# A change to a kernel

A Trainium2 kernel in raw Bass for eight cores. Each change is traced through the code before it is run; then its result is given, and at the end why.

## The inputs

From the reference program:

~~~python
kernel_name = 'mk_xattn_seq_d4_seqx_r8_eb9bf3'
~~~

The reference program's inputs, by name, type and shape, before any split over the cores:

~~~text
x: float32 [8, 100, 256]
ctx_1024: float32 [8, 1444, 128]
pos_1xS: int32 [1, 100]
mask_BxS2_bk0: bool [8, 1444]
mask_BxS_ik0: int32 [8, 100]
L0_xattn_ln_q_g: float32 [256]
L0_xattn_ln_q_b: float32 [256]
L0_xattn_Wq: float32 [256, 1024]
L0_xattn_Wkv: float32 [128, 2048]
L0_xattn_Wo: float32 [1024, 256]
L0_xattn_attn_gate: float32 [1]
L0_xattn_ln_ff_g: float32 [256]
L0_xattn_ln_ff_b: float32 [256]
L0_xattn_W1: float32 [256, 1024]
L0_xattn_W2: float32 [1024, 256]
L0_xattn_ff_gate: float32 [1]
L1_xattn_ln_in_w: float32 [256]
L1_xattn_ln_post_attn_w: float32 [256]
L1_xattn_ln_post_cross_w: float32 [256]
L1_xattn_v_qkv: float32 [256, 768]
L1_xattn_l_qkv: float32 [256, 768]
L1_xattn_v_dense: float32 [256, 256]
L1_xattn_l_dense: float32 [256, 256]
L1_xattn_cq_w: float32 [256, 128]
L1_xattn_ckv_w: float32 [128, 256]
L1_xattn_cdense_w: float32 [128, 256]
L1_xattn_v_gate: float32 [256, 688]
L1_xattn_v_up: float32 [256, 688]
L1_xattn_v_down: float32 [688, 256]
L1_xattn_l_gate: float32 [256, 688]
L1_xattn_l_up: float32 [256, 688]
L1_xattn_l_down: float32 [688, 256]
L2_xattn_W_mem: float32 [256, 128]
L2_xattn_W_gate: float32 [256, 512]
L2_xattn_b_gate: float32 [256]
L2_xattn_norm_w: float32 [256]
L3_xattn_W_mem: float32 [256, 128]
L3_xattn_W_gate: float32 [256, 512]
L3_xattn_b_gate: float32 [256]
L3_xattn_norm_w: float32 [256]
~~~

## The kernel

This version passes the check below. Parts that the changes do not touch are left out, as marked.

~~~python
import numpy as np
import concourse.bass as bass
from concourse import mybir
from contextlib import ExitStack
FP32 = mybir.dt.float32
FP32R = mybir.dt.float32r
U8 = mybir.dt.uint8
I32 = mybir.dt.int32
ALU = mybir.AluOpType
ACT = mybir.ActivationFunctionType
AX = mybir.AxisListType
CORES = 8
P = 128
S, D = 100, 256
C = D // P
SK, DM = 1444, 128
HEADS = 16
DH0 = 64
F0 = HEADS * DH0
M0 = F0 // P
HD1, CHD1 = 16, 8
FF1 = 688
FC1 = -(-FF1 // P)
BIG = 3.0e38
CAUSAL = 1.0e30
FMAX = 3.4e38
CHUNKS, FULL = 12, 10
TAIL = (SK - FULL * P) // 2
assert FULL * P + 2 * TAIL == SK
PIECES = [(0, 512), (512, 1024), (1024, SK)]
NP = len(PIECES)
def chunk_rows(c):
    return P if c < FULL else TAIL
def chunk_start(c):
    return c * P if c < FULL else FULL * P + (c - FULL) * TAIL
BLOCKS = [(P, 0, 4), (P, 4, 8), (P, 8, FULL), (TAIL, FULL, CHUNKS)]
UNITS0 = [[P] * 4, [P] * 3, [P] * 3, [P, P, HEADS * S - 12 * P]]
QUADS = 4
ROUNDS = HEADS // QUADS
HQ = P // QUADS
EARLY = (3, 2, 9)
RING = 3
FILL0 = (-1, -1, -1, 0, 1, 3, 5, 6, 7)
TILES1 = ROUNDS * CHUNKS
CVW = 2 * HQ - 2 * CHD1
AHEAD1 = CHUNKS + 3
STEP1 = 4
RING1 = 2 * STEP1
WIDE1 = 27
REST_SLOT = 2 * QUADS - 1
MAX_ROW = 3 * CHD1
FULL1 = QUADS * S // P
REST1 = QUADS * S - FULL1 * P
ROWS1 = [(0, u) for u in range(FULL1 + 1)] + [(None, FULL1)] + [(r, u) for r in range(1, ROUNDS) for u in range(FULL1)]
PIECES1 = NP * len(ROWS1)
LAST1 = [NP * (FULL1 + 1) - 1] + [NP * (FULL1 + 2 + r * FULL1) - 1 for r in range(1, ROUNDS)]
QP = 4
GU = [[0, 1, 2], [3, 4], [5]]
VEC = {n: k for k, n in enumerate(
    ["ln_q_g", "ln_q_b", "ln_ff_g", "ln_ff_b", "ln_in", "ln_cross", "ln_post", "n2", "n3", "b2", "b3"])}
SIGNS = 2 * len(VEC)
NVEC = SIGNS + 3 + ROUNDS
VAR_BANK = [1, 1, 1, 1, 7, 4, 4]
TOKEN_COL = {2: 0, 5: 1}
def build_layers(nc, ins, out):
    ctx = ExitStack()
    with ctx:
        def sb(name, shape, dt=FP32):
            return ctx.enter_context(nc.sbuf_tensor(name, shape, dt))
        def sem(name):
            return ctx.enter_context(nc.semaphore(name))
# ... lines 72 to 87 left out
        hmask4 = sb("hmask4", [P, QUADS])
# ... lines 89 to 92 left out
        negmin3 = sb("negmin3", [P, 8, NP])
# ... lines 94 to 106 left out
        qr = sb("qr", [P, 2, HEADS * S], FP32R)
# ... lines 108 to 117 left out
        wmem = sb("wmem", [P, 2, C, DM])
        wmemT = sb("wmemT", [P, 2, D])
        wgate = sb("wgate", [P, 2, 4, D])
        ps = ctx.enter_context(nc.psum_tensor("ps", [P, 8, 512], FP32))
        thi, tlo = split[:, 0:SK], split[:, SK:2 * SK]
        nhi, nlo = (split[:, 2 * SK + n * CHUNKS * DM:2 * SK + (n + 1) * CHUNKS * DM]
                    .rearrange("p (c d) -> p c d", c=CHUNKS) for n in range(2))
        kst = split[:, 0:ROUNDS * SK].rearrange("p (r k) -> p r k", r=ROUNDS)
        khi, klo = bias[:, :].bitcast(FP32R), early[:, 0:SK].bitcast(FP32R)
        qbd = outT[:, :].rearrange("p (m i t) -> p m i t", m=M0, i=2)
        qhi, qlo = qr[:, 0, :], qr[:, 1, :]
        qz = qr[:, 0, :].rearrange("p (r g q) -> p r g q", r=ROUNDS, g=QUADS)
        qrest = qr[:, 1, 1024:1024 + (ROUNDS - 1) * HQ * (ROUNDS - 1)].rearrange("p (r c) -> p r c", r=ROUNDS - 1)
        qf = qr[:, 0, :].rearrange("p (r c) -> p r c", r=ROUNDS)
        pthi, ptlo = pt[:, :, 0, :], pt[:, :, 1, :]
        unused = big8[:, :, :].rearrange("p m t -> p (m t)")[:, 0:3 * D].rearrange("p (n d) -> p n d", n=3)
        mask_u8 = wide[:, 6, 0:SK // 4].bitcast(U8)
        wq = early[:, 0:2048].rearrange("p (c n) -> p c n", c=C)
        wk0 = early[:, 2048:3072].rearrange("p (c n) -> p c n", c=M0)
        wv0 = early[:, 3072:4096]
        wo = early[:, 4096:6144].rearrange("p (c n) -> p c n", c=M0)
        w1 = early[:, 6144:8192].rearrange("p (c n) -> p c n", c=C)
        w2 = early[:, 8192:10240].rearrange("p (c n) -> p c n", c=M0)
        wgu = early[:, 0:5504].rearrange("p (g e c n) -> p g e c n", g=2, e=2, c=C)
        wdown = early[:, 5504:8576].rearrange("p (e c n) -> p e c n", e=2, c=FC1)
# ... lines 143 to 165 left out
        negs = diag[:, :, :].rearrange("p u k -> p (u k)").rearrange("p (n c) -> p n c", c=HQ)
        cqs = rbc[:, 0:ROUNDS * S]
        qsgn = big8[:, 0:4, :].rearrange("p r q -> p (r q)")
        qfin = big8[:, 4:8, :]
# ... lines 170 to 179 left out
        def vcol(name, c):
            return vec[:, 2 * VEC[name] + c:2 * VEC[name] + c + 1]
        token_of = vec[0:S, SIGNS:SIGNS + 1]
        q_lo_rows, q_sign = (vec[:, SIGNS + n:SIGNS + n + 1] for n in range(1, 3))
        def round_rows(r):
            return vec[:, SIGNS + 3 + r:SIGNS + 4 + r]
# ... lines 186 to 194 left out
        DENSE = ["q0", "o0", "f1", "f2", "qk", "rt", "vt", "d1", "cq", "cd", "gu", "dn",
# ... lines 196 to 199 left out
        ATT = ["q_mm", "q_hi", "q_lo", "t_hi", "t_lo", "n_hi", "n_lo", "bias", "s_mm", "s_neg", "nmax", "p_exp", "rden",
               "t_mm", "pt_hi", "pt_lo", "pv_mm", "rb_mm", "rb_sb", "o_ev", "c_mm", "c_ev"]
        A0 = {n: sem(f"a0_{n}") for n in ATT}
        A1 = {n: sem(f"a1_{n}") for n in ["q_z", "q_p", "s_mm", "smax", "nmax", "neg_t", "st_mm", "p_exp", "pv_mm",
                                          "pv_cp", "u_ok", "den_mm", "o_ev", "made"]}
# ... lines 205 to 211 left out
        AM = {l: {n: sem(f"a{l}_{n}") for n in ["s_mm", "nmax", "p_exp", "rden", "t_mm", "pt_a", "pt_v",
# ... lines 213 to 215 left out
        def wait(eng, s, n):
            if n > 0:
                eng.wait_ge(s, n)
        def unit_index(g, u):
            return sum(len(x_) for x_ in UNITS0[:g]) + u
        def unit_col(g, u):
            return P * unit_index(g, u)
        def slot0(g, u):
            return 4 * (g % 2) + u
        def plan0(k):
            if k == 0:
                pieces = [(1, u, j) for u in range(len(UNITS0[1])) for j in range(NP)]
                return list(zip(FILL0, pieces))
            if k == len(UNITS0) - 1:
                return []
            pieces = [(k + 1, u, j) for u in range(len(UNITS0[k + 1])) for j in range(NP)]
            n = len(pieces)
            return [(m * 8 // n, it) for m, it in enumerate(pieces)]
        EXPS = [4, 8, 9, 10]
        EXP_LAG = 1
        C0_STEP = 6
        RDEN0, RB0, COSSIN = 1, 8, 4
        def piece1(n):
            return *ROWS1[n // NP], n % NP
        def slot1(n):
            r, u = ROWS1[n // NP]
            return REST_SLOT if r is None else QUADS * (r % 2) + u
        def bank1(t):
            return 3 + t % RING if t < WIDE1 else (3 + t - WIDE1) % (2 * RING)
        STEPS1 = TILES1 // STEP1
        def pieces_by(t):
            return min(PIECES1, AHEAD1 + t + 1 + min(1, max(t, 0) // 4))
        def pieces1(t):
            return range(pieces_by(t - 1), pieces_by(t))
        NEG_STEP = {}
# ... lines 251 to 255 left out
        def _(sp):
            def ld(dst, src, s):
                sp.dma_start(dst, src).then_inc(load[s], 16)
# ... lines 259 to 293 left out
            def stack(r, n, part):
                for g in range(QUADS):
                    row, of = HQ * g + n * CHD1, HQ * g + r * CHD1
                    ld(kst[row:row + CHD1, r, :].bitcast(FP32), part[of:of + CHD1, :].bitcast(FP32), f"kst{r}")
            sp.wait_ge(k_one, 1)
            sp.wait_ge(k_hi, NP)
            stack(0, 0, khi)
            stack(0, 2, khi)
            sp.wait_ge(k_fin, NP)
            stack(0, 1, klo)
            for r in range(1, ROUNDS):
# ... lines 305 to 307 left out
            for r in range(ROUNDS):
                sp.wait_ge(load[f"kst{r}"], 16 * 3 * QUADS)
            for g in range(2):
                for e in range(2):
# ... lines 312 to 320 left out
        def _(pe):
            def mean():
                pe.wait_ge(load["x"], 16)
                pe.wait_ge(consts, 1)
                for c in range(C):
                    last = pe.matmul(ps[:, 0, 0:S], avg[:, :], x[:, c, :], start=c == 0, stop=c == C - 1)
                last.then_inc(mean_mm, 1)
            def var(n):
                pe.wait_ge(squared, n + 1)
                for c in range(C):
                    last = pe.matmul(ps[:, VAR_BANK[n], 0:S], avg[:, :], xn[:, c, :], start=c == 0, stop=c == C - 1)
                if n in TOKEN_COL:
                    for c in range(C):
                        last = pe.matmul(ps[0:S, VAR_BANK[n], P:P + 1], xn[:, c, :], avg[:, 0:1],
                                         start=c == 0, stop=c == C - 1)
                last.then_inc(var_mm, 1)
            def dense(dst, ops):
                for n, (w, v) in enumerate(ops):
                    last = pe.matmul(dst, w, v, start=n == 0, stop=n == len(ops) - 1)
                return last
            def k_piece(j):
                k0, k1 = PIECES[j]
                if j == 0:
                    pe.wait_ge(load["l1att"], 64)
                    pe.wait_ge(A0["s_neg"], NP * 13)
                pe.matmul(ps[:, j, 0:k1 - k0], wck[:, :], rawT[:, k0:k1], start=True, stop=True).then_inc(k_mm, 1)
            def cv_tile(t):
                if t == 2:
                    pe.wait_ge(fold_ok, 1)
                for c in range(4 * t, 4 * t + 4):
                    last = pe.matmul(ps[0:chunk_rows(c), 6 + t % 2, (c % 4) * DM:(c % 4 + 1) * DM],
                                     rawT[:, chunk_start(c):chunk_start(c) + chunk_rows(c)], wcv[:, :],
                                     start=True, stop=True)
                last.then_inc(cv_mm, 1)
            def keep_warm(n, bank):
                for _ in range(n):
                    pe.matmul(ps[:, bank, :], qlo[:, 0:P], qlo[:, 0:512], start=True, stop=True)
            def start_clock(n):
                for _ in range(n):
                    pe.matmul(ps[:, 7, 0:P], avg[:, :], ones[:, :], start=True, stop=True)
# ... lines 361 to 384 left out
            def s0_piece(g, u, j):
# ... lines 386 to 390 left out
                if n < NP:
                    pe.wait_ge(a["t_lo"], n + 1)
                wait(pe, a["s_neg"], n - NP + 1)
                dst = ps[0:m, j, 0:k1 - k0]
                for i, (w, v) in enumerate([(qhi, thi), (qhi, tlo), (qlo, thi)]):
                    last = pe.matmul(dst, w[:, col:col + m], v[:, k0:k1], start=i == 0, stop=i == 2)
                last.then_inc(a["s_mm"], 1)
            def t0_tile(k, c):
                tt = k * CHUNKS + c
                if c == 0:
                    pe.wait_ge(a["p_exp"], unit_index(k, len(UNITS0[k]) - 1) + 1)
                wait(pe, a["pt_lo"], tt - RING + 1)
                for u in range(len(UNITS0[k])):
                    last = pe.transpose(ps[0:chunk_rows(c), 3 + tt % RING, u * P:(u + 1) * P],
                                        wide[:, slot0(k, u), chunk_start(c):chunk_start(c) + chunk_rows(c)],
                                        ident[:, :])
                last.then_inc(a["t_mm"], 1)
            def pv0_tile(k, c):
                tt, kr, w = k * CHUNKS + c, chunk_rows(c), sum(UNITS0[k])
                for n, block_ in enumerate(BLOCKS):
                    if k == 0 and c == block_[1]:
                        pe.wait_ge(a["n_lo"], n + 1)
                if c == 0:
                    wait(pe, a["o_ev"], k)
                pe.wait_ge(a["pt_lo"], tt + 1)
                for i, (lh, rh) in enumerate([(nhi, pthi), (nhi, ptlo), (nlo, pthi)]):
                    last = pe.matmul(ps[:, 6, 0:w], lh[0:kr, c, :], rh[0:kr, tt % RING, 0:w],
                                     start=c == 0 and i == 0, stop=c == CHUNKS - 1 and i == 2)
                last.then_inc(a["pv_mm"], 1)
            def rb0(k):
                s = slot0(k, 0)
                pe.wait_ge(a["rden"], k + 1)
                wait(pe, a["rb_sb"], k)
                if k == 0:
                    pe.wait_ge(cossin_ok, 1)
                for u, rows in enumerate(UNITS0[k]):
                    last = pe.transpose(ps[:, 7, u * P:u * P + rows],
                                        rdn[0:rows, s + u:s + u + 1].to_broadcast([rows, P]), ident[0:rows, 0:rows])
                last.then_inc(a["rb_mm"], 1)
            def c0_heads(ns):
                for h in ns:
                    r, p_ = DH0 * (h % 2), h // 2
                    last = pe.matmul(ps[r:r + DH0, p_ // 4, (p_ % 4) * S:(p_ % 4 + 1) * S],
                                     wv0[:, h * DH0:(h + 1) * DH0], outT[:, h * S:(h + 1) * S], start=True, stop=True)
                return last
# ... lines 436 to 439 left out
            for k in range(len(UNITS0)):
# ... lines 441 to 443 left out
                for s in range(CHUNKS + 2):
# ... lines 445 to 460 left out
                    if k == len(UNITS0) - 1 and s == C0_STEP:
                        pe.wait_ge(load["wv0"], 32)
                        pe.wait_ge(a["o_ev"], k)
                        pe.wait_ge(k_fin, NP)
                        c0_heads(range(8)).then_inc(a["c_mm"], 1)
                        c0_heads(range(8, 12)).then_inc(a["c_mm"], 1)
            def o0_rows(first, end):
                for m in range(C):
                    for p_ in range(first, end):
                        last = pe.matmul(ps[:, 4 + m, 0:S], wo[:, p_, m * P:(m + 1) * P], big8[:, p_, :],
                                         start=p_ == 0, stop=p_ == M0 - 1)
                return last
# ... lines 473 to 502 left out
            cv_tile(1)
            def experts(w, c0, c1):
                return [(w[:, e, c, c0:c1], xe[:, e, c, :]) for e in range(2) for c in range(C)]
            var(2)
# ... lines 507 to 532 left out
            for n in range(4):
                pe.wait_ge(kbd_ok if n < 2 else kbd_p, n % 2 + 1)
                pe.matmul(ps[0:S, n, 0:4 * S], qk[:, n // 2, :], kbd[:, 4 * n:4 * n + 4, :], start=False, stop=True)\
                  .then_inc(sa_s, 1)
# ... lines 537 to 569 left out
                if r == 0:
                    last.then_inc(mm["cq"], 1)
                    var(3)
            last.then_inc(mm["cq"], 1)
            b = A1
            def s1_piece(n):
                r, u, j = piece1(n)
                k0, k1 = PIECES[j]
                if n == 0:
                    pe.wait_ge(b["q_z"], 1)
                    pe.wait_ge(load["kst0"], 16 * 3 * QUADS)
                elif r is None and j == 0:
                    pe.wait_ge(b["q_p"], 1 + 2 * ROUNDS)
                    for q in range(1, ROUNDS):
                        pe.wait_ge(load[f"kst{q}"], 16 * 3 * QUADS)
                wait(pe, b["smax"], n - NP + 1)
                if r is None:
                    for q in range(1, ROUNDS):
                        last = pe.matmul(ps[0:HQ * (ROUNDS - 1), j, 0:k1 - k0], qrest[:, q - 1, :], kst[:, q, k0:k1],
                                         start=q == 1, stop=q == ROUNDS - 1)
                else:
                    c0, c1 = u * P, min((u + 1) * P, QUADS * S)
                    last = pe.matmul(ps[0:c1 - c0, j, 0:k1 - k0], qf[:, r, c0:c1], kst[:, r, k0:k1], start=True, stop=True)
                last.then_inc(b["s_mm"], 1)
            def neg1_rows(first, count):
                for i in range(count):
                    last = pe.transpose(ps[0:HQ, 7, i * P:(i + 1) * P], negs[:, first + i, :], ident[:, :])
                last.then_inc(b["neg_t"], 1)
            def neg1(r):
                pe.wait_ge(b["nmax"], 1 if r == 0 else r + 2)
                if r == 0:
                    pe.wait_ge(fold_ok, 2)
                neg1_rows(0 if r == 0 else FULL1 + 2 + (r - 1) * FULL1, FULL1 + 1 if r == 0 else FULL1)
            def neg1_rest():
                pe.wait_ge(b["nmax"], 2)
                neg1_rows(FULL1 + 1, 1)
            def st1_tile(t):
                r, c = divmod(t, CHUNKS)
                kr, ks = chunk_rows(c), chunk_start(c)
                if c == 0:
                    pe.wait_ge(b["q_z"], 3 if r == 0 else r + 4)
                if t < WIDE1 + RING:
                    wait(pe, b["p_exp"], t - RING + 1)
                elif t < WIDE1 + 2 * RING:
                    pe.wait_ge(b["smax"], PIECES1)
                else:
                    pe.wait_ge(b["p_exp"], t - 2 * RING + 1)
                pe.matmul(ps[0:kr, bank1(t), 0:QUADS * S], kst[:, r, ks:ks + kr],
                          qz[:, r, :, :].rearrange("p g q -> p (g q)"), start=True, stop=True).then_inc(b["st_mm"], 1)
            def pv1_tile(t):
                r, c = divmod(t, CHUNKS)
                kr, w = chunk_rows(c), HQ // 2 * (r // 2)
                if t == 0:
# ... lines 623 to 628 left out
                    last = pe.matmul(ps[HQ * g:HQ * (g + 1), 6, 0:S], cvx[0:kr, c, g, w:w + HQ],
                                     pt32[0:kr, t % RING1, g * S:(g + 1) * S], start=c == 0, stop=c == CHUNKS - 1)
                last.then_inc(b["pv_mm"], 1)
            def den1(r):
                pe.wait_ge(b["pv_cp"], r + 1)
                pe.matmul(ps[:, 7, 0:S], densel[:, r, :], csum[:, r, :], start=r == 0, stop=r == ROUNDS - 1)\
                  .then_inc(b["den_mm"], 1)
            keep_warm(3, 3)
            cv_tile(2)
            for n in range(CHUNKS):
                s1_piece(n)
                keep_warm(1, 3)
            for n in range(CHUNKS, AHEAD1 - 1):
                s1_piece(n)
            neg1(0)
            s1_piece(AHEAD1 - 1)
            for p_ in range(STEPS1 + 1):
                if p_ < STEPS1:
                    for i in range(STEP1):
                        t = STEP1 * p_ + i
                        st1_tile(t)
                        for n in pieces1(t):
                            s1_piece(n)
                        if i == STEP1 - 2 and p_ == 0:
                            neg1_rest()
                        if i == STEP1 - 2 and p_ in NEG_STEP:
                            neg1(NEG_STEP[p_])
                if p_ > 0:
                    for t in range(STEP1 * (p_ - 1), STEP1 * p_):
                        pv1_tile(t)
                if p_ == STEPS1 - 2:
                    for r in range(ROUNDS - 1):
                        den1(r)
            den1(ROUNDS - 1)
            keep_warm(3, 5)
            pe.wait_ge(b["o_ev"], 1)
            for m in range(C):
# ... lines 666 to 672 left out
            def gu_batch(i):
                for g in range(2):
                    for m in GU[i]:
                        rows = min(P, FF1 - m * P)
                        k = (m - GU[i][0]) * S
                        last = dense(ps[0:rows, 2 * i + g, k:k + S],
                                     [(wgu[:, g, e, c, m * P:m * P + rows], xe[:, e, c, :])
                                      for e in range(2) for c in range(C)])
                    last.then_inc(mm["gu"], 1)
            def down_batch(i):
                pe.wait_ge(gu_v, i + 1)
                for c in GU[i]:
                    rows = min(P, FF1 - c * P)
                    for m in range(C):
                        for e in range(2):
                            last = pe.matmul(ps[:, 6 + m, 0:S], wdown[0:rows, e, c, m * P:(m + 1) * P],
                                             hexp[0:rows, e, c, :], start=c == 0 and e == 0,
                                             stop=c == FC1 - 1 and e == 1)
                return last
# ... lines 692 to 697 left out
            for l in (2, 3):
# ... lines 699 to 708 left out
                def gate_x(m):
                    for n in range(C):
                        pe.matmul(ps[:, 5 + 2 * m, 0:S], wgate[:, l - 2, n, m * P:(m + 1) * P], x[:, n, :],
                                  start=n == 0, stop=False)
# ... lines 713 to 717 left out
                for j, (k0, k1) in enumerate(PIECES):
                    pe.matmul(ps[0:S, j, 0:k1 - k0], qm, rawT[:, k0:k1], start=True, stop=True).then_inc(a_["s_mm"], 1)
                if l == 3:
                    pe.wait_ge(norm_ok, 2 * 3)
                    gate_x(0)
                gate_x(1)
                def transposes(j):
                    pe.wait_ge(a_["p_exp"], j + 1)
                    for c in range(4 * j, 4 * j + 4):
                        kr, ks = chunk_rows(c), chunk_start(c)
                        bank = 3 + j if j < 2 else 2 if c < FULL else 1
                        last = pe.transpose(ps[0:kr, bank, (c % 4) * S:(c % 4 + 1) * S], probs[:, ks:ks + kr],
                                            ident[0:S, 0:S])
                    last.then_inc(a_["t_mm"], 1)
                def pv(c0, c1):
                    for c in range(c0, c1):
                        kr = chunk_rows(c)
                        last = pe.matmul(ps[:, 6, 0:S], rawn[0:kr, c, :], ptm[0:kr, c * S:(c + 1) * S],
                                         start=c == 0, stop=c == CHUNKS - 1)
                    return last
# ... lines 738 to 762 left out
        def _(act):
            tables = [0]
            def table(func):
                act.activation(warm[:, tables[0]:tables[0] + 1], eps5[:, 0:1], func)
                tables[0] += 1
            def norm(n, then, centre=False, token=None):
                if centre:
                    act.wait_ge(centred, n + 1)
# ... lines 771 to 789 left out
            def k_hi_piece(j):
                k0, k1 = PIECES[j]
                act.wait_ge(k_mm, j + 1)
                act.activation(khi[:, k0:k1], ps[:, j, 0:k1 - k0], ACT.Copy).then_inc(k_hi, 1)
            def cv_out(t):
                act.wait_ge(cv_mm, t + 1)
                if t == 0:
                    act.wait_ge(A1["made"], 1)
                n = HQ // 2
                for k, (rows, c0, c1) in enumerate([(P, 0, 4)] if t < 2 else [(P, 0, 2), (TAIL, 2, 4)]):
                    bank = ps[0:rows, 6 + t % 2, :].rearrange("p (c g s d) -> p c g s d", c=4, g=QUADS, s=2)
                    for side in range(2):
                        last = act.activation(cvx[0:rows, 4 * t + c0:4 * t + c1, :, side * HQ:side * HQ + n],
                                              bank[:, c0:c1, :, side, :], ACT.Copy)
                    last.then_inc(cv_ok, 1)
# ... lines 805 to 814 left out
            def t0_hi(j):
                k0, k1 = PIECES[j]
                act.activation(thi[:, k0:k1], rawT[:, k0:k1], ACT.Copy).then_inc(a["t_hi"], 1)
            def q0_hi(xq):
                act.wait_ge(a["q_mm"], xq + 1)
                act.activation(qhi[:, 4 * S * xq:4 * S * (xq + 1)], ps[:, 4 + xq, 0:4 * S], ACT.Copy).then_inc(a["q_hi"], 1)
# ... lines 821 to 827 left out
            def p0_exp(g, u):
                s, m = slot0(g, u), UNITS0[g][u]
                act.wait_ge(a["nmax"], unit_index(g, u) + 1)
                act.activation(wide[0:m, s, :], wide[0:m, s, :], ACT.Exp, bias=negmax[0:m, s:s + 1], scale=-1.0,
                               accum_out=den[0:m, s:s + 1]).then_inc(a["p_exp"], 1)
            def pt0_hi(k, c):
                tt, kr, w = k * CHUNKS + c, chunk_rows(c), sum(UNITS0[k])
                wait(act, a["pv_mm"], tt - RING + 1)
                act.wait_ge(a["t_mm"], tt + 1)
                act.activation(pthi[0:kr, tt % RING, 0:w], ps[0:kr, 3 + tt % RING, 0:w], ACT.Copy).then_inc(a["pt_hi"], 1)
            def rb0_out(k):
                w = sum(UNITS0[k])
                wait(act, a["o_ev"], k)
                act.wait_ge(a["rb_mm"], k + 1)
                act.activation(rbc[:, 0:w], ps[:, 7, 0:w], ACT.Copy).then_inc(a["rb_sb"], 1)
            def c0_out(n, first, end):
                act.wait_ge(a["c_mm"], n)
                act.activation(big8[:, first:end, :], ps[:, first // 4, first % 4 * S:(first % 4 + end - first) * S]
                               .rearrange("p (m t) -> p m t", t=S), ACT.Copy).then_inc(a["c_ev"], 1)
# ... lines 847 to 919 left out
            def p1_exp(t):
                kr = chunk_rows(t % CHUNKS)
                wait(act, b["pv_mm"], t - RING1 + 1)
                act.wait_ge(b["st_mm"], t + 1)
                act.activation(pt32[0:kr, t % RING1, 0:QUADS * S], ps[0:kr, bank1(t), 0:QUADS * S], ACT.Exp)\
                   .then_inc(b["p_exp"], 1)
            def pv1_out(r):
                act.wait_ge(b["pv_mm"], CHUNKS * (r + 1))
                act.activation(csum[:, r, :], ps[:, 6, 0:S], ACT.Copy).then_inc(b["pv_cp"], 1)
# ... lines 929 to 967 left out
        def _(dve):
            steps = [0]
            def chain(ins_):
                steps[0] += 1
                ins_.then_inc(norm_step, 1)
                dve.wait_ge(norm_step, steps[0])
            def both(ap):
                return ap.unsqueeze(1).to_broadcast([P, C, S])
            def centre(n):
                dve.wait_ge(mean_mm, n + 1)
                dve.tensor_tensor(xc[:, :, :], x[:, :, :], both(ps[:, 0, 0:S]), ALU.subtract).then_inc(centred, 1)
            def norm(n, g, bvec=None, src=x, dst=xn):
                dve.wait_ge(std_ok, n + 1)
                chain(dve.reciprocal(rstd[:, :], rstd[:, :]))
                if bvec is not None:
# ... lines 983 to 986 left out
                    for c in range(C):
                        dve.tensor_scalar(xn[:, c, :], xn[:, c, :], vcol(bvec, c), None, ALU.add).then_inc(norm_ok, 1)
                    return
                for c in range(C):
                    dve.scalar_tensor_tensor(dst[:, c, :], src[:, c, :], vcol(g, c), rstd[:, :], ALU.mult, ALU.mult)\
                       .then_inc(norm_ok, 1)
            def operands(name, g):
                dve.wait_ge(ev[name], 1)
                dve.wait_ge(vm_ok, 3)
                for e, m in enumerate((vm, lm)):
                    for c in range(C):
                        last = dve.scalar_tensor_tensor(xe[:, e, c, :], x[:, c, :], vcol(g, c), m[:, :], ALU.mult, ALU.mult)
                last.then_inc(xe_l, 1)
            def deviations(n):
                dve.wait_ge(std_ok, n + 1)
                chain(dve.reciprocal(rstd[:, :], rstd[:, :]))
            def token_deviations(k):
                dve.wait_ge(tok_std, k + 1)
                dve.reciprocal(rtok[0:S, k:k + 1], rtok[0:S, k:k + 1]).then_inc(tok_ok, 1)
            def residual(name, bank, gcol=None):
                dve.wait_ge(mm[name], 1)
                if gcol is None:
                    dve.tensor_tensor(x[:, :, :], ps[:, bank:bank + 2, 0:S], x[:, :, :], ALU.add).then_inc(ev[name], 1)
                else:
                    dve.scalar_tensor_tensor(x[:, :, :], ps[:, bank:bank + 2, 0:S], tgate[:, gcol:gcol + 1], x[:, :, :],
                                             ALU.mult, ALU.add).then_inc(ev[name], 1)
            def k_lo_piece(j):
                k0, k1 = PIECES[j]
                dve.wait_ge(k_hi, j + 1)
                dve.tensor_tensor(klo[:, k0:k1], ps[:, j, 0:k1 - k0], khi[:, k0:k1].bitcast(FP32), ALU.subtract)\
                   .then_inc(k_fin, 1)
# ... lines 1018 to 1028 left out
            def t0_lo(j):
                k0, k1 = PIECES[j]
                dve.wait_ge(a["t_hi"], j + 1)
                dve.tensor_tensor(tlo[:, k0:k1], rawT[:, k0:k1], thi[:, k0:k1].bitcast(FP32), ALU.subtract)\
                   .then_inc(a["t_lo"], 1)
            def q0_lo(xq):
                c0, c1 = 4 * S * xq, 4 * S * (xq + 1)
                dve.wait_ge(a["q_hi"], xq + 1)
                dve.tensor_tensor(qlo[:, c0:c1], ps[:, 4 + xq, 0:4 * S], qhi[:, c0:c1].bitcast(FP32), ALU.subtract)\
                   .then_inc(a["q_lo"], 1)
# ... lines 1039 to 1042 left out
            def s0_neg(g, u, j):
# ... lines 1044 to 1052 left out
                dve.tensor_tensor_reduce(out=wide[0:m, s, k0:k1], in0=ps[0:m, j, 0:k1 - k0], in1=bias[0:m, k0:k1],
                                         scale=-1.0, scalar=FMAX, op0=ALU.add, op1=ALU.min,
                                         accum_out=negmin3[0:m, s, j:j + 1]).then_inc(a["s_neg"], 1)
                if j == NP - 1:
                    dve.wait_ge(a["s_neg"], n + 1)
                    dve.tensor_reduce(negmax[0:m, s:s + 1], negmin3[0:m, s, :], AX.X, ALU.min).then_inc(a["nmax"], 1)
            def r0den(g):
                s, e = slot0(g, 0), slot0(g, 0) + len(UNITS0[g])
                dve.wait_ge(a["p_exp"], unit_index(g, len(UNITS0[g]) - 1) + 1)
                wait(dve, a["rb_mm"], g)
                last_rows = UNITS0[g][-1]
                if last_rows < P:
                    dve.reciprocal(rdn[:, s:e - 1], den[:, s:e - 1])
                    dve.reciprocal(rdn[0:last_rows, e - 1:e], den[0:last_rows, e - 1:e]).then_inc(a["rden"], 1)
                else:
                    dve.reciprocal(rdn[:, s:e], den[:, s:e]).then_inc(a["rden"], 1)
            def pt0_lo(k, c):
                tt, kr, w = k * CHUNKS + c, chunk_rows(c), sum(UNITS0[k])
                dve.wait_ge(a["pt_hi"], tt + 1)
                dve.tensor_tensor(ptlo[0:kr, tt % RING, 0:w], ps[0:kr, 3 + tt % RING, 0:w],
                                  pthi[0:kr, tt % RING, 0:w].bitcast(FP32), ALU.subtract).then_inc(a["pt_lo"], 1)
            def o0_ev(k):
                w, c0 = sum(UNITS0[k]), unit_col(k, 0)
                dve.wait_ge(a["pv_mm"], (k + 1) * CHUNKS)
                dve.wait_ge(a["rb_sb"], k + 1)
                dve.tensor_tensor(outT[:, c0:c0 + w], ps[:, 6, 0:w], rbc[:, 0:w], ALU.mult).then_inc(a["o_ev"], 1)
            for u in range(len(UNITS0[0])):
                for j in range(NP):
# ... lines 1081 to 1118 left out
            dve.wait_ge(rope, 2)
            dve.tensor_tensor(qk[:, :, :], ropd, rotd[:, :, :], ALU.add).then_inc(rope, 1)
            dve.wait_ge(rope, 3)
            for n in range(2):
# ... lines 1123 to 1126 left out
            for n in range(4):
# ... lines 1128 to 1134 left out
                dve.tensor_tensor(sself[:, n, :].rearrange("p (h k) -> p h k", h=4), heads,
                                  smax[:, 4 * n:4 * n + 4].unsqueeze(2).to_broadcast([S, 4, S]), ALU.add).then_inc(sa_x, 1)
            for n in range(4):
                dve.wait_ge(sa_e, EXPS[n])
                dve.tensor_reduce(srec[:, 4 * n:4 * n + 4], sself[:, n, :].rearrange("p (h k) -> p h k", h=4), AX.X,
                                  ALU.add).then_inc(sa_den, 1)
            dve.wait_ge(sa_den, 4)
            dve.reciprocal(srec, srec).then_inc(sa_den, 1)
# ... lines 1143 to 1158 left out
            dve.scalar_tensor_tensor(qsgn[:, 0:S].bitcast(FP32R), ps[:, 5, 0:S], q_sign, rstd[:, :], ALU.mult, ALU.mult)
            chain(dve.tensor_tensor(cqs[:, 0:S], ps[:, 5, 0:S], rstd[:, :], ALU.mult))
            chain(dve.scalar_tensor_tensor(qfin[:, 0, :], cqs[:, 0:S], q_lo_rows, qsgn[:, 0:S], ALU.mult, ALU.add))
            dve.tensor_tensor(qz[:, 0, :, :], qfin[:, 0, :].unsqueeze(1).to_broadcast([P, QUADS, S]),
                              hmask4[:, :].unsqueeze(2).to_broadcast([P, QUADS, S]), ALU.mult).then_inc(b["q_z"], 1)
            dve.wait_ge(mm["cq"], 2)
            dve.tensor_tensor(cqs[:, S:ROUNDS * S].rearrange("p (r q) -> p r q", r=ROUNDS - 1),
                              ps[:, 4, S:ROUNDS * S].rearrange("p (r q) -> p r q", r=ROUNDS - 1),
                              rstd[:, :].unsqueeze(1).to_broadcast([P, ROUNDS - 1, S]), ALU.mult).then_inc(b["q_z"], 1)
            def s1_max(n):
                r, u, j = piece1(n)
                k0, k1 = PIECES[j]
                rows = HQ * (ROUNDS - 1) if r is None else REST1 if u == FULL1 else P
                dve.wait_ge(b["s_mm"], n + 1)
                dve.tensor_reduce(negmin3[0:rows, slot1(n), j:j + 1], ps[0:rows, j, 0:k1 - k0], AX.X, ALU.max)\
                   .then_inc(b["smax"], 1)
                if r is None and j == NP - 1:
                    dve.wait_ge(b["smax"], n + 1)
                    dve.tensor_reduce(negs[0:rows, FULL1 + 1, MAX_ROW:MAX_ROW + 1], negmin3[0:rows, REST_SLOT, :], AX.X, ALU.max,
                                      negate=True).then_inc(b["nmax"], 1)
                if n in LAST1:
                    first, count = n // NP - u, u + 1
                    if r == 0:
                        dve.wait_ge(b["made"], 2)
                    dve.wait_ge(b["smax"], n + 1)
                    dve.tensor_reduce(negs[:, first:first + count, MAX_ROW],
                                      negmin3[:, QUADS * (r % 2):QUADS * (r % 2) + count, :], AX.X, ALU.max, negate=True)\
                       .then_inc(b["nmax"], 1)
            def neg1_out(r):
                dve.wait_ge(b["neg_t"], 1 if r == 0 else r + 2)
                w = QUADS * S if r == 0 else FULL1 * P
                dve.tensor_tensor(qf[0:HQ, r, 0:w], ps[0:HQ, 7, 0:w], qf[0:HQ, r, 0:w].bitcast(FP32), ALU.add)\
                   .then_inc(b["q_z"], 1)
            def neg1_rest_out():
                dve.wait_ge(b["neg_t"], 2)
                rest = ps[0:HQ, 7, 0:HQ * (ROUNDS - 1)].rearrange("p (r c) -> p r c", c=HQ)[:, :, 0:REST1]
                dve.tensor_tensor(qf[0:HQ, 1:ROUNDS, FULL1 * P:QUADS * S], rest,
                                  qf[0:HQ, 1:ROUNDS, FULL1 * P:QUADS * S].bitcast(FP32), ALU.add).then_inc(b["q_z"], 1)
            def u1(r):
                dve.wait_ge(b["pv_cp"], r + 1)
                if r == 0:
                    dve.tensor_scalar(cT, csum[:, r, :], round_rows(r), None, ALU.mult).then_inc(b["u_ok"], 1)
                else:
                    dve.wait_ge(b["u_ok"], r)
                    dve.scalar_tensor_tensor(cT, csum[:, r, :], round_rows(r), cT, ALU.mult, ALU.add).then_inc(b["u_ok"], 1)
            for n in range(CHUNKS + 1):
                s1_max(n)
            neg1_out(0)
            for n in range(CHUNKS + 1, AHEAD1):
                s1_max(n)
            for p_ in range(STEPS1):
                for i in range(STEP1):
                    for n in pieces1(STEP1 * p_ + i):
                        s1_max(n)
                    if i == STEP1 - 2 and p_ == 0:
                        neg1_rest_out()
                    if i == STEP1 - 2 and p_ in NEG_STEP:
                        neg1_out(NEG_STEP[p_])
                if p_ > 1 and STEP1 * (p_ - 1) % CHUNKS == 0:
                    u1(STEP1 * (p_ - 1) // CHUNKS - 1)
            u1(ROUNDS - 1)
            dve.wait_ge(b["den_mm"], ROUNDS)
            chain(dve.reciprocal(rden1, ps[:, 7, 0:S]))
            dve.wait_ge(b["u_ok"], ROUNDS)
            dve.tensor_tensor(cT, cT, rden1, ALU.mult).then_inc(b["o_ev"], 1)
            residual("cd", 0)
            operands("cd", "ln_post")
            deviations(4)
# ... lines 1227 to 1229 left out
            for i, ms in enumerate(GU):
                rows, m0, m1 = min(P, FF1 - ms[0] * P), ms[0], ms[-1] + 1
                def tokens(ap):
                    return ap[0:rows].unsqueeze(1).to_broadcast([rows, len(ms), S])
                def bank(g):
                    return ps[0:rows, 2 * i + g, 0:len(ms) * S].rearrange("p (m t) -> p m t", t=S)
                dve.wait_ge(mm["gu"], 2 * i + 1)
                dve.tensor_tensor(gsilu[0:rows, m0:m1, :], bank(0), tokens(rstd[:, :]), ALU.mult).then_inc(gu_h, 1)
                dve.wait_ge(mm["gu"], 2 * i + 2)
                for e, re in enumerate((rv, rl)):
# ... lines 1240 to 1247 left out
            for l in (2, 3):
# ... lines 1249 to 1253 left out
                if l == 2:
                    dve.tensor_reduce(negmax[0:S, 0:1], negmin3[0:S, 0, :], AX.X, ALU.max, negate=True).then_inc(a_["nmax"], 1)
                else:
                    chain(dve.tensor_reduce(negmax[0:S, 1:2], negmin3[0:S, 0, :], AX.X, ALU.max, negate=True))
                    dve.wait_ge(tok_ok, 2)
                    dve.tensor_tensor(negmax[0:S, 0:1], negmax[0:S, 1:2], rtok[0:S, 1:2], ALU.mult).then_inc(a_["nmax"], 1)
                for j in range(2):
                    dve.wait_ge(a_["t_mm"], j + 1)
                    dve.tensor_copy(ptm[:, 4 * j * S:4 * (j + 1) * S], ps[:, 3 + j, 0:4 * S]).then_inc(a_["pt_v"], 1)
                dve.wait_ge(a_["p_exp"], NP)
                chain(dve.tensor_reduce(den[0:S, 0:1], den3[0:S, :], AX.X, ALU.add))
                dve.reciprocal(rdn[0:S, 0:1], den[0:S, 0:1]).then_inc(a_["rden"], 1)
# ... lines 1266 to 1274 left out
                dve.wait_ge(fuse, 2 * (l - 2) + 1)
                dve.tensor_tensor(fused[:, :, :], x[:, :, :], gate[:, :, :], ALU.add).then_inc(fuse, 1)
                dve.wait_ge(fuse, 2 * (l - 2) + 2)
                dve.tensor_tensor(xn[:, :, :], fused[:, :, :], fused[:, :, :], ALU.mult).then_inc(squared, 1)
# ... lines 1279 to 1282 left out
        def _(pool):
# ... lines 1284 to 1292 left out
            pool.wait_ge(load["mask"], 32)
            pool.tensor_scalar(bias[:, :], mask_u8, BIG, -BIG, ALU.mult, ALU.add).then_inc(a["bias"], 1)
            pool.wait_ge(load["ctx"], 32)
            for n, (rows, c0, c1) in enumerate(BLOCKS):
                pool.tensor_copy(nhi[0:rows, c0:c1, :], rawn[0:rows, c0:c1, :]).then_inc(a["n_hi"], 1)
                pool.wait_ge(a["n_hi"], n + 1)
                pool.tensor_tensor(nlo[0:rows, c0:c1, :], rawn[0:rows, c0:c1, :], nhi[0:rows, c0:c1, :].bitcast(FP32),
# ... lines 1300 to 1304 left out
            pool.wait_ge(pos_ok, 2)
            pool.tensor_tensor(pos_f, pos_f, pos_neg, ALU.add).then_inc(pos_ok, 1)
            pool.wait_ge(pos_ok, 3)
            pool.tensor_scalar(pos_f, pos_f, 0.0, float(S - 1), ALU.max, ALU.min).then_inc(pos_ok, 1)
            pool.wait_ge(pos_ok, 4)
            pool.wait_ge(load["consts"], 16)
            pool.tensor_scalar(onehot, pos_f[0:S, :], token_of, None, ALU.is_equal).then_inc(pos_ok, 1)
            pool.tensor_scalar(tt_one, tt_i, 1.0, None, ALU.is_equal).then_inc(vm_ok, 1)
            pool.wait_ge(vm_ok, 1)
            pool.tensor_tensor(vm[:, 0:S - 1], tt_one[:, 0:S - 1], tt_one[:, 1:S], ALU.mult).then_inc(vm_ok, 1)
            pool.wait_ge(vm_ok, 2)
            pool.tensor_scalar(lm[:, :], vm[:, :], -1.0, 1.0, ALU.mult, ALU.add).then_inc(vm_ok, 1)
            pool.wait_ge(load["l1att"], 64)
            for c in range(C):
# ... lines 1319 to 1324 left out
            pool.wait_ge(A0["pv_mm"], len(UNITS0) * CHUNKS)
            pool.memset(cvx[:, :, :, HQ // 2:HQ], 1.0).then_inc(A1["made"], 1)
            pool.memset(kst.bitcast(FP32), 1.0).then_inc(k_one, 1)
            pool.wait_ge(load["rot"], 48)
            pool.tensor_copy(ident_r, ident[0:S, 0:S])
# ... lines 1330 to 1332 left out
            pool.memset(qrest.bitcast(FP32), 0.0)
            pool.memset(negs, 0.0).then_inc(A1["made"], 1)
            pool.wait_ge(rope, 3)
            for n in range(2, 4):
                pool.tensor_tensor(kbd[:, 4 * n:4 * n + 4, :], qk[:, 2 + n // 2, :].unsqueeze(1).to_broadcast([P, 4, S]),
                                   hmask8[:, 4 * (n % 2):4 * (n % 2) + 4].unsqueeze(2).to_broadcast([P, 4, S]), ALU.mult)\
                    .then_inc(kbd_p, 1)
            b = A1
            pool.wait_ge(b["q_z"], 2)
            rest = slice(S, ROUNDS * S)
            pool.tensor_scalar(qsgn[:, rest].bitcast(FP32R), cqs[:, rest], q_sign, None, ALU.mult).then_inc(b["q_p"], 1)
            pool.wait_ge(b["q_p"], 1)
            pool.tensor_scalar(cqs[:, rest], cqs[:, rest], q_lo_rows, None, ALU.mult).then_inc(b["q_p"], 1)
            pool.wait_ge(b["q_p"], 2)
            pool.tensor_tensor(qfin[:, 1:ROUNDS, :].rearrange("p r q -> p (r q)"), cqs[:, rest], qsgn[:, rest], ALU.add)\
                .then_inc(b["q_p"], 1)
            pool.wait_ge(b["q_p"], 3)
            for r in range(1, ROUNDS):
                pool.tensor_tensor(qz[:, r, :, :], qfin[:, r, :].unsqueeze(1).to_broadcast([P, QUADS, S]),
                                   hmask4[:, :].unsqueeze(2).to_broadcast([P, QUADS, S]), ALU.mult).then_inc(b["q_p"], 1)
            pool.wait_ge(b["q_p"], 2 + ROUNDS)
            for r in range(1, ROUNDS):
                pool.tensor_copy(qrest[:, r - 1, HQ * (r - 1):HQ * (r - 1) + REST1],
                                 qf[:, r, FULL1 * P:QUADS * S].bitcast(FP32)).then_inc(b["q_p"], 1)
            pool.wait_ge(fold_mm, 2)
            for c in range(C):
                pool.tensor_scalar(wmem[:, 1, c, :], wmem[:, 1, c, :], vcol("n2", c), None, ALU.mult).then_inc(gfold, 1)
    return nc
def _columns(v):
    return v.reshape(C, P).T
def _chunks(w):
    return w.reshape(-1, P, w.shape[1]).transpose(1, 0, 2)
def _stacked(w):
    s = np.zeros((w.shape[0], ROUNDS, QUADS, HQ), w.dtype)
    heads = w.reshape(w.shape[0], QUADS, ROUNDS, CHD1).transpose(0, 2, 1, 3)
    for n in range(3):
        s[:, :, :, n * CHD1:(n + 1) * CHD1] = heads
    return s.reshape(w.shape[0], ROUNDS, P)
# ... lines 1371 to 1385 left out
        hmask4=(np.arange(P)[:, None] // HQ == np.arange(QUADS)[None]).astype(f),
        causal=np.where(np.tril(np.ones((S, S), bool)), f(0), f(-CAUSAL)).astype(f))
def kernel(**inputs):
# ... lines 1389 to 1418 left out
    for core in range(CORES):
# ... lines 1420 to 1423 left out
    aps = {n[3:]: nc.dram_tensor(n, v.shape, mybir.dt.from_np(v.dtype), kind="ExternalInput").ap()
           for n, v in maps[0].items()}
    out = nc.dram_tensor("out_xT", (P, C, S), FP32, kind="ExternalOutput").ap()
# ... lines 1427 to 1430 left out
~~~

## The check

Each version is built for the chip and then run in the instruction-level simulator with its race detector on. The run must end, and the outputs must be finite and agree with the reference within bounds. A version can fail by a data race, a semaphore race, a deadlock, NaN or inf, wrong values, a read of memory that it has not written, or a refusal by the build. The simulator fills memory that was never written with NaN and refuses most reads of bytes that still belong to an earlier tile.

## Change 1, to the kernel above

~~~diff
--- before.py
+++ after.py
@@ -46,14 +46,15 @@
 AHEAD1 = CHUNKS + 3
 STEP1 = 4
 RING1 = 2 * STEP1
-WIDE1 = 27
+WIDE1 = 24
 REST_SLOT = 2 * QUADS - 1
 MAX_ROW = 3 * CHD1
 FULL1 = QUADS * S // P
 REST1 = QUADS * S - FULL1 * P
-ROWS1 = [(0, u) for u in range(FULL1 + 1)] + [(None, FULL1)] + [(r, u) for r in range(1, ROUNDS) for u in range(FULL1)]
+ROWS1 = [(0, u) for u in range(FULL1)] + [(None, FULL1)] + [(r, u) for r in range(1, ROUNDS) for u in range(FULL1)]
 PIECES1 = NP * len(ROWS1)
-LAST1 = [NP * (FULL1 + 1) - 1] + [NP * (FULL1 + 2 + r * FULL1) - 1 for r in range(1, ROUNDS)]
+FIRST1 = [0] + [FULL1 + 1 + (r - 1) * FULL1 for r in range(1, ROUNDS)]
+LAST1 = [NP * (first + FULL1) - 1 for first in FIRST1]
 QP = 4
 GU = [[0, 1, 2], [3, 4], [5]]
 VEC = {n: k for k, n in enumerate(
@@ -127,7 +128,7 @@
         qbd = outT[:, :].rearrange("p (m i t) -> p m i t", m=M0, i=2)
         qhi, qlo = qr[:, 0, :], qr[:, 1, :]
         qz = qr[:, 0, :].rearrange("p (r g q) -> p r g q", r=ROUNDS, g=QUADS)
-        qrest = qr[:, 1, 1024:1024 + (ROUNDS - 1) * HQ * (ROUNDS - 1)].rearrange("p (r c) -> p r c", r=ROUNDS - 1)
+        qrest = qr[:, 1, 1024:1024 + ROUNDS * P].rearrange("p (r c) -> p r c", r=ROUNDS)
         qf = qr[:, 0, :].rearrange("p (r c) -> p r c", r=ROUNDS)
         pthi, ptlo = pt[:, :, 0, :], pt[:, :, 1, :]
         unused = big8[:, :, :].rearrange("p m t -> p (m t)")[:, 0:3 * D].rearrange("p (n d) -> p n d", n=3)
@@ -579,17 +580,19 @@
                     pe.wait_ge(b["q_z"], 1)
                     pe.wait_ge(load["kst0"], 16 * 3 * QUADS)
                 elif r is None and j == 0:
-                    pe.wait_ge(b["q_p"], 1 + 2 * ROUNDS)
+                    pe.wait_ge(b["q_p"], 3 + ROUNDS)
                     for q in range(1, ROUNDS):
                         pe.wait_ge(load[f"kst{q}"], 16 * 3 * QUADS)
+                elif r is not None and r > 0 and u == 0 and j == 0:
+                    pe.wait_ge(b["q_p"], 3 + ROUNDS + r)
                 wait(pe, b["smax"], n - NP + 1)
                 if r is None:
-                    for q in range(1, ROUNDS):
-                        last = pe.matmul(ps[0:HQ * (ROUNDS - 1), j, 0:k1 - k0], qrest[:, q - 1, :], kst[:, q, k0:k1],
-                                         start=q == 1, stop=q == ROUNDS - 1)
+                    for q in range(ROUNDS):
+                        last = pe.matmul(ps[:, j, 0:k1 - k0], qrest[:, q, :], kst[:, q, k0:k1],
+                                         start=q == 0, stop=q == ROUNDS - 1)
                 else:
-                    c0, c1 = u * P, min((u + 1) * P, QUADS * S)
-                    last = pe.matmul(ps[0:c1 - c0, j, 0:k1 - k0], qf[:, r, c0:c1], kst[:, r, k0:k1], start=True, stop=True)
+                    last = pe.matmul(ps[:, j, 0:k1 - k0], qf[:, r, u * P:(u + 1) * P], kst[:, r, k0:k1],
+                                     start=True, stop=True)
                 last.then_inc(b["s_mm"], 1)
             def neg1_rows(first, count):
                 for i in range(count):
@@ -599,15 +602,15 @@
                 pe.wait_ge(b["nmax"], 1 if r == 0 else r + 2)
                 if r == 0:
                     pe.wait_ge(fold_ok, 2)
-                neg1_rows(0 if r == 0 else FULL1 + 2 + (r - 1) * FULL1, FULL1 + 1 if r == 0 else FULL1)
+                neg1_rows(FIRST1[r], FULL1)
             def neg1_rest():
                 pe.wait_ge(b["nmax"], 2)
-                neg1_rows(FULL1 + 1, 1)
+                neg1_rows(FULL1, 1)
             def st1_tile(t):
                 r, c = divmod(t, CHUNKS)
                 kr, ks = chunk_rows(c), chunk_start(c)
                 if c == 0:
-                    pe.wait_ge(b["q_z"], 3 if r == 0 else r + 4)
+                    pe.wait_ge(b["q_z"], r + 4)
                 if t < WIDE1 + RING:
                     wait(pe, b["p_exp"], t - RING + 1)
                 elif t < WIDE1 + 2 * RING:
@@ -638,9 +641,10 @@
             for n in range(CHUNKS):
                 s1_piece(n)
                 keep_warm(1, 3)
+            neg1(0)
             for n in range(CHUNKS, AHEAD1 - 1):
                 s1_piece(n)
-            neg1(0)
+            neg1_rest()
             s1_piece(AHEAD1 - 1)
             for p_ in range(STEPS1 + 1):
                 if p_ < STEPS1:
@@ -649,8 +653,6 @@
                         st1_tile(t)
                         for n in pieces1(t):
                             s1_piece(n)
-                        if i == STEP1 - 2 and p_ == 0:
-                            neg1_rest()
                         if i == STEP1 - 2 and p_ in NEG_STEP:
                             neg1(NEG_STEP[p_])
                 if p_ > 0:
@@ -1168,16 +1170,15 @@
             def s1_max(n):
                 r, u, j = piece1(n)
                 k0, k1 = PIECES[j]
-                rows = HQ * (ROUNDS - 1) if r is None else REST1 if u == FULL1 else P
                 dve.wait_ge(b["s_mm"], n + 1)
-                dve.tensor_reduce(negmin3[0:rows, slot1(n), j:j + 1], ps[0:rows, j, 0:k1 - k0], AX.X, ALU.max)\
+                dve.tensor_reduce(negmin3[:, slot1(n), j:j + 1], ps[:, j, 0:k1 - k0], AX.X, ALU.max)\
                    .then_inc(b["smax"], 1)
                 if r is None and j == NP - 1:
                     dve.wait_ge(b["smax"], n + 1)
-                    dve.tensor_reduce(negs[0:rows, FULL1 + 1, MAX_ROW:MAX_ROW + 1], negmin3[0:rows, REST_SLOT, :], AX.X, ALU.max,
+                    dve.tensor_reduce(negs[:, FULL1, MAX_ROW:MAX_ROW + 1], negmin3[:, REST_SLOT, :], AX.X, ALU.max,
                                       negate=True).then_inc(b["nmax"], 1)
                 if n in LAST1:
-                    first, count = n // NP - u, u + 1
+                    first, count = FIRST1[r], FULL1
                     if r == 0:
                         dve.wait_ge(b["made"], 2)
                     dve.wait_ge(b["smax"], n + 1)
@@ -1186,14 +1187,14 @@
                        .then_inc(b["nmax"], 1)
             def neg1_out(r):
                 dve.wait_ge(b["neg_t"], 1 if r == 0 else r + 2)
-                w = QUADS * S if r == 0 else FULL1 * P
+                w = FULL1 * P
                 dve.tensor_tensor(qf[0:HQ, r, 0:w], ps[0:HQ, 7, 0:w], qf[0:HQ, r, 0:w].bitcast(FP32), ALU.add)\
                    .then_inc(b["q_z"], 1)
             def neg1_rest_out():
                 dve.wait_ge(b["neg_t"], 2)
-                rest = ps[0:HQ, 7, 0:HQ * (ROUNDS - 1)].rearrange("p (r c) -> p r c", c=HQ)[:, :, 0:REST1]
-                dve.tensor_tensor(qf[0:HQ, 1:ROUNDS, FULL1 * P:QUADS * S], rest,
-                                  qf[0:HQ, 1:ROUNDS, FULL1 * P:QUADS * S].bitcast(FP32), ALU.add).then_inc(b["q_z"], 1)
+                rest = ps[0:HQ, 7, 0:P].rearrange("p (r c) -> p r c", c=HQ)[:, :, 0:REST1]
+                dve.tensor_tensor(qf[0:HQ, :, FULL1 * P:QUADS * S], rest,
+                                  qf[0:HQ, :, FULL1 * P:QUADS * S].bitcast(FP32), ALU.add).then_inc(b["q_z"], 1)
             def u1(r):
                 dve.wait_ge(b["pv_cp"], r + 1)
                 if r == 0:
@@ -1201,17 +1202,18 @@
                 else:
                     dve.wait_ge(b["u_ok"], r)
                     dve.scalar_tensor_tensor(cT, csum[:, r, :], round_rows(r), cT, ALU.mult, ALU.add).then_inc(b["u_ok"], 1)
-            for n in range(CHUNKS + 1):
+            for n in range(LAST1[0] + 2):
                 s1_max(n)
             neg1_out(0)
+            for n in range(LAST1[0] + 2, CHUNKS + 1):
+                s1_max(n)
+            neg1_rest_out()
             for n in range(CHUNKS + 1, AHEAD1):
                 s1_max(n)
             for p_ in range(STEPS1):
                 for i in range(STEP1):
                     for n in pieces1(STEP1 * p_ + i):
                         s1_max(n)
-                    if i == STEP1 - 2 and p_ == 0:
-                        neg1_rest_out()
                     if i == STEP1 - 2 and p_ in NEG_STEP:
                         neg1_out(NEG_STEP[p_])
                 if p_ > 1 and STEP1 * (p_ - 1) % CHUNKS == 0:
@@ -1347,13 +1349,12 @@
             pool.tensor_tensor(qfin[:, 1:ROUNDS, :].rearrange("p r q -> p (r q)"), cqs[:, rest], qsgn[:, rest], ALU.add)\
                 .then_inc(b["q_p"], 1)
             pool.wait_ge(b["q_p"], 3)
+            for r in range(ROUNDS):
+                pool.tensor_scalar(qrest[:, r, HQ * r:HQ * r + REST1], qfin[:, r, FULL1 * P - (QUADS - 1) * S:S],
+                                   hmask4[:, QUADS - 1:QUADS], None, ALU.mult).then_inc(b["q_p"], 1)
             for r in range(1, ROUNDS):
                 pool.tensor_tensor(qz[:, r, :, :], qfin[:, r, :].unsqueeze(1).to_broadcast([P, QUADS, S]),
                                    hmask4[:, :].unsqueeze(2).to_broadcast([P, QUADS, S]), ALU.mult).then_inc(b["q_p"], 1)
-            pool.wait_ge(b["q_p"], 2 + ROUNDS)
-            for r in range(1, ROUNDS):
-                pool.tensor_copy(qrest[:, r - 1, HQ * (r - 1):HQ * (r - 1) + REST1],
-                                 qf[:, r, FULL1 * P:QUADS * S].bitcast(FP32)).then_inc(b["q_p"], 1)
             pool.wait_ge(fold_mm, 2)
             for c in range(C):
                 pool.tensor_scalar(wmem[:, 1, c, :], wmem[:, 1, c, :], vcol("n2", c), None, ALU.mult).then_inc(gfold, 1)
~~~

### Trace

1. Inventory, in diff order.
 - Constants: `WIDE1` 27 to 24; `ROWS1` loses `(0, 3)`; `FIRST1` is new; `LAST1` is recomputed.
 - `qrest`: four rounds of 128 columns in `qr[:, 1, 1024:1536]`.
 - `s1_piece`: new `q_p` waits, a rest row over four rounds, full 128-row outputs in banks 0 to 2.
 - `neg1`, `neg1_rest`: new `negs` indices. `st1_tile`: waits `q_z` r + 4.
 - PE order: `neg1(0)` after piece 11, `neg1_rest` before piece 14.
 - DVE: `s1_max` over all partitions; `neg1_out` width 384; `neg1_rest_out` covers rounds 0 to 3 and runs earlier.
 - Pool: `qrest` is made from `qfin` before the three `qz` products; the three copies from `qf` and their wait `q_p` 6 are gone.

2. Numbers. QUADS·S = 400, so `FULL1` = 3 and `REST1` = 16. `ROWS1` has 3 + 1 + 9 = 13 rows and `PIECES1` = 39. `FIRST1` = [0, 4, 7, 10]; `LAST1` = [8, 20, 29, 38]. Pieces 0..8 are round 0, 9..11 the rest row, 12..20 round 1, 21..29 round 2, 30..38 round 3. The highest `negs` index is 12, where the old one was 13.

3. Are the `qrest` bytes legal and meaningful? 1024 + 512 = 1536, below 1600. The source slice starts at 384 − 300 = 84 and ends at 100: 16 columns, equal to columns 384..399 of `qf` (quadrant 3). The factor `hmask4[:, 3:4]` is that quadrant's mask. Destination columns 32r..32r+15 lie inside 128, and the others are zero from `pool.memset(qrest.bitcast(FP32), 0.0)`. All operands are in SBUF, which Pool may access. Aliases that omitted lines may place in columns 1312..1535 cannot be checked.

4. Rest row values. Output partition 32q + i receives round q's score, since the other rounds add zeros there. The transposed maximum sits in row 24 at column 32r + i, and the `rest` view [32, 4, 16] matches the target [32, 4, 16]. Unused rows hold finite zeros. The values agree on an ordered run.

5. Could PE and DVE block each other? Piece 11 needs `smax` 9; DVE runs `s1_max` 0..9 before `neg1_out(0)`. PE then issues `neg1(0)`, whose `nmax` 1 comes at n = 8. Piece 12 needs `smax` 10, already given. Piece 13 needs `smax` 11, given after `neg1_out(0)`. `neg1_rest` needs `nmax` 2, given at n = 11. DVE's n = 12 needs piece 12, which PE issues before `neg1_rest`. Piece 14 needs `smax` 12. No cycle appears in this part; the producer of `fold_ok` is not printed.

6. Bank 7 reuse: `neg1_rest` overwrites what `neg1_out(0)` reads. It waits for `nmax` 2, raised by a DVE instruction queued behind `neg1_out(0)`. The Trainium skill's PSUM page gives VectorE a strict FIFO queue, so this read precedes the increment. The same holds for `neg1(1)` with `nmax` 3 after `neg1_rest_out`.

7. `q_z` counts: 1 and 2 from the preparation, 3 from `neg1_out(0)`, 4 from the rest, then 5, 6, 7. `st1_tile` waits 4, 5, 6, 7 for rounds 0..3. These agree.

8. `WIDE1` = 24. Tiles 24, 25, 26 take banks 3, 4, 5 and wait `p_exp` 22, 23, 24, the tiles 21..23 in those banks. Tiles 27..29 take banks 0..2 behind `smax` 39. Tile 30 takes bank 3 and waits `p_exp` 25, for tile 24. `pieces_by(22)` = min(39, 15 + 22 + 1 + 1) = 39, so every piece is issued before tile 27. `NEG_STEP` is filled in omitted lines.

9. `q_p` counts. Three early increments, then four `qrest` writes giving 4..7, then `qz[:, 1]`, `qz[:, 2]`, `qz[:, 3]` giving 8, 9, 10. Piece 9 waits `3 + ROUNDS` = 7, enough for `qrest`. Piece 12 waits 8, piece 21 waits 9, piece 30 waits 10. Each score piece therefore finds its own `qf` round complete.

10. Who else touches `qf` of rounds 2 and 3? `neg1_rest_out` reads and writes `qf[0:HQ, :, FULL1 * P:QUADS * S]`, which includes rounds 1, 2 and 3. Its wait is `dve.wait_ge(b["neg_t"], 2)`. Which `q_p` value does that carry? PE raises `neg_t` to 2 in `neg1_rest`, after piece 13 and before piece 14. The largest `q_p` wait PE has met by then is piece 12's, 8. Values 9 and 10 are first required at pieces 21 and 30, both later in PE order.

11. Does another edge close this? DVE's own waits before that point are `s_mm` up to 13, `smax`, `made` 2, `neg_t` and the earlier `mm["cq"]`. None exceeds PE's knowledge of `q_p` 8, and `made` 2 is raised by Pool long before `qz[:, 2]`. The `kst` loads depend on `k_one`, `k_hi` and `k_fin` in the printed lines, not on `q_p`. In the old code piece 12 waited `1 + 2 * ROUNDS` = 9, which followed all three `qz` products and the copies, and so ordered the rest update as well.

12. Consequence: Pool's write of `qz[:, 2, :, :]` and `qz[:, 3, :, :]`, in partitions 0..31 and columns 384..399, is unordered with DVE's in-place add on the same SBUF bytes. If Pool lands last, the −max in row 24 is erased for these columns. Round 1 is covered by `q_p` 8, and round 0, which DVE wrote itself, by the `q_z` 1 that PE waits for before piece 0 and that `s_mm` carries back to DVE. `neg1_out(2)` and `neg1_out(3)` touch only columns 0..383 and follow `nmax` 4 and 5, whose pieces waited 9 and 10, so they are safe.

13. Weighing. Indices, counts, banks and the handshake hold. The missing order between Pool's last two `qz` products and `neg1_rest_out` rests on printed lines and is there whatever the timing, so the race detector should report it before any wrong value is compared. The forecast is a data race on `qr[:, 0]` in rounds 2 and 3.

Verdict before the run: it fails with a data race (chance of passing: 6 in 100).

### Result

The version failed with a data race.

~~~text
RaceCondition: Single-core race (core 0)
READ(qr) without proper synchronization with prior op WRITE(qr) which is Pool instruction #49, but this READ is only synchronized with Pool instructions through #48.
Prior Instruction I-2899 :  PL TensorTensor out=[dt.float32r@qr_set+800:[[3200, 128], [1, 400]]] in=[dt.float32@big8_set+600:[[800, 128], [0, 4], [1, 100]], dt.float32@hmask4_set:[[4, 128], [1, 4], [0, 100]]] op=AluOpType.mult  update:S[a1_q_p]++1
Current Instruction I-2632 : DVE TensorTensor wait:S[a1_neg_t]>=2 out=[dt.float32r@qr_set+384:[[3200, 32], [400, 4], [1, 16]]] in=[dt.float32@ps_set+3584:[[4096, 32], [32, 4], [1, 16]], dt.float32@qr_set+384:[[3200, 32], [400, 4], [1, 16]]] op=AluOpType.add  update:S[a1_q_z]++1
~~~

## Trying a fix

Steps 10 to 12 found this fault. Pool #49 writes 400 columns at `qr_set+800`, so it is `qz[:, 2]`, raising `a1_q_p` to 9. The DVE add in `neg1_rest_out`, whose four rounds start at `qr_set+384`, is ordered only through #48, `qz[:, 1]`. It needs `q_p` 10, covering round 3 too. Waiting there leaves PE's staged waits intact.

~~~diff
--- before.py
+++ after.py
@@ -1193,4 +1193,5 @@
             def neg1_rest_out():
                 dve.wait_ge(b["neg_t"], 2)
+                dve.wait_ge(b["q_p"], 2 + 2 * ROUNDS)
                 rest = ps[0:HQ, 7, 0:P].rearrange("p (r c) -> p r c", c=HQ)[:, :, 0:REST1]
                 dve.tensor_tensor(qf[0:HQ, :, FULL1 * P:QUADS * S], rest,
~~~

The count 2 + 2 * ROUNDS is 10: three preparations, four `qrest` writes and three `qz` products. DVE then reads and adds after all of Pool's writes to `qf`. Those products need only `q_z` 2, which DVE has already supplied, and earlier `q_p` counts, which Pool raises itself, so no cycle arises. The remaining risk is an omitted alias of the wider `qrest` or an omitted `NEG_STEP` rule that does not fit the new pieces; both seem less likely than a pass. Chance of passing: 86 in 100.

The patched version passed the check.

The pass confirms that `q_p` 10 orders the rest update and that no further fault shows in the check; it was not run on a chip. The patch cures the fault. It gives up overlap: the update, DVE's later maxima and PE's work from `st1_tile(0)` on wait for rounds 2 and 3. PE's waits at pieces 21 and 30 are "intact" only as text: `st1_tile(0)`, issued before piece 15, waits for `q_z` 4, which the update raises and which now implies `q_p` 10. The forecast's alias and `NEG_STEP` risks concerned left-out lines.

## Why change 1 failed

The deciding rule comes from the skill's overview: engines run unsynchronized and are ordered only through semaphores. Before the change the rest row's wait, `1 + 2 * ROUNDS` = 9, was on the last Pool step that raises `q_p`, and `neg_t` carried that order to DVE.

A chip is exposed too: a late Pool write puts zero over −max in row 24, and DVE may also read old bytes. How often it would happen was not measured.

The trace in hindsight. The forecast was right. Steps 9 to 11 decided it and hold: the `q_p` count, the value 8 carried by `neg_t` 2, and the search for another edge. Step 12 named the bytes in rounds 2 and 3; the message confirms round 2, and round 3 follows from the same count.

The producer of `fold_ok`, the `NEG_STEP` table and aliases of columns 1312..1535 rested on left-out lines and were marked so. The patched version's pass, with only the DVE wait added, settles these three for the check.

To carry over. When one wait on a producer's last count is split into smaller per-round waits, check every consumer that relied on it through another engine, especially an update that spans all rounds: a carried count, or a wait of its own, must order it after the producer's last write to any round it touches.
